# A change to a kernel

A Trainium2 kernel in raw Bass. Each change is traced through the code before it is run; then its result is given, and at the end why.

## The kernel

This version passes the check below. Parts that the changes do not touch are left out, as marked.

~~~python
from contextlib import ExitStack
import numpy as np
import concourse.bass as bass
from concourse import mybir
ALU = mybir.AluOpType
ACT = mybir.ActivationFunctionType
AX = mybir.AxisListType.X
F32 = mybir.dt.float32
F16 = mybir.dt.float16
BF16 = mybir.dt.bfloat16
P = 128
BATCH, SEQ, DIM = 16, 100, 512
TOK = BATCH * SEQ
KT = DIM // P
CB = 4
CH = CB * SEQ
NCH = BATCH // CB
# ... lines 18 to 20 left out
GROUPS = HEADS // 4
HID = 4 * DIM
HT = HID // P
# ... lines 24 to 30 left out
class Steps:
    def __init__(self, core, name, per=1, depth=0):
        self.sem, self.per, self.depth = core.sem(name), per, depth
    def start(self, engine):
        engine.sem_inc(self.sem, self.per * self.depth)
    def after(self, n, part=None):
        return n * self.per + self.depth * self.per + (self.per if part is None else part)
    def room(self, n):
        return n * self.per + self.per
class Slots:
    def __init__(self, core, name, slots, per, depth=0):
# ... lines 42 to 51 left out
    def sem(self, name):
        handle = self.sems.enter_context(self.nc.semaphore(name))
        if self.sems is not self.whole:
            self.early.append(handle)
        return handle
# ... lines 57 to 97 left out
class LayerNorm:
    def __init__(self, core, ctx, tag, group, banks=2):
        self.core, self.group, self.tag = core, group, tag
        self.stat, self.small = Steps(core, f"{tag}_stats", per=group), Steps(core, f"{tag}_small", per=12)
        self.rooted, self.normed = Steps(core, f"{tag}_rooted"), Steps(core, f"{tag}_normed")
        self.turned, self.hi = Steps(core, f"{tag}_turned", depth=2), Steps(core, f"{tag}_hi")
        self.lo = Steps(core, f"{tag}_lo", depth=max(banks, 1))
        self.st = core.sb(ctx, f"{tag}_st", [SEQ, group, 6], F32)
        self.t = core.sb(ctx, f"{tag}_t", [SEQ, 10, group], F32)
        if banks:
            self.take_buffers(ctx, banks)
    def take_buffers(self, ctx, banks):
# ... lines 110 to 115 stand in the diff
                                     ).then_inc(self.stat.sem, 1)
    def cols(self, ap, b):
        return ap[:, :, bass.ds(b * SEQ, SEQ)]
    def sums(self, p):
        return self.ps[p % self.nb][:, 0:KT * SEQ].rearrange("p (k s) -> p k s", k=KT)
    def statistics(self, dve, g, taken=False):
        if not taken:
            for j in range(self.group):
                self.moments(dve, g * self.group + j, j)
        self.before_root(dve, g)
        self.after_root(dve, g)
    def counted(self, dve, g, steps):
        def done(ins):
            steps[0] += 1
            ins.then_inc(self.small.sem, 1)
            dve.wait_ge(self.small.sem, self.small.after(g, steps[0]))
        return done
    def before_root(self, dve, g):
        nc, st = self.core.nc, self.st
        mean_sum, diff, m2, mean, d2, var = (self.t[:, k, :] for k in range(6))
        done = self.counted(dve, g, [0])
        dve.wait_ge(self.stat.sem, self.stat.after(g))
        done(nc.vector.tensor_tensor(mean_sum, st[:, :, 1], st[:, :, 4], ALU.add))
        done(nc.vector.tensor_tensor(diff, st[:, :, 1], st[:, :, 4], ALU.subtract))
        done(nc.vector.tensor_tensor(m2, st[:, :, 2], st[:, :, 5], ALU.add))
        done(nc.vector.tensor_scalar(mean, mean_sum, 0.5, None, ALU.mult))
        done(nc.vector.tensor_tensor(d2, diff, diff, ALU.mult))
        done(nc.vector.scalar_tensor_tensor(var, d2, DIM / 4.0, m2, ALU.mult, ALU.add))
        done(nc.vector.tensor_scalar(var, var, 1.0 / DIM, LN_EPS, ALU.mult, ALU.add))
    def after_root(self, dve, g):
        nc = self.core.nc
        var, std, r0, q, rstd = (self.t[:, k, :] for k in range(5, 10))
        done = self.counted(dve, g, [7])
        dve.wait_ge(self.rooted.sem, self.rooted.after(g))
        done(nc.vector.reciprocal(r0, std))
        done(nc.vector.tensor_tensor(q, r0, r0, ALU.mult))
        done(nc.vector.tensor_tensor(q, q, var, ALU.mult))
        done(nc.vector.tensor_scalar(q, q, -0.5, 1.5, ALU.mult, ALU.add))
        done(nc.vector.tensor_tensor(rstd, r0, q, ALU.mult))
    def root(self, act, g):
        act.wait_ge(self.small.sem, self.small.after(g, 7))
        self.core.nc.scalar.activation(self.t[:, 6, :], self.t[:, 5, :], ACT.Sqrt).then_inc(self.rooted.sem, 1)
    def norm(self, dve, b, p, j):
        dve.wait_ge(self.turned.sem, self.turned.room(b))
        row = self.core.x_rows[:, bass.ds(b, 1), :].rearrange("p b f -> p (b f)")
        self.core.nc.vector.tensor_scalar(self.h[:, p, :], row, self.t[:, 3, bass.ds(j, 1)],
                                          self.t[:, 9, bass.ds(j, 1)], ALU.subtract, ALU.mult
                                          ).then_inc(self.normed.sem, 1)
    def turn(self, pe, b, p):
        pe.wait_ge(self.normed.sem, self.normed.after(b))
        pe.wait_ge(self.lo.sem, self.lo.room(b))
        for k in range(KT):
            last = self.core.nc.tensor.transpose(self.ps[p % self.nb][:, k * SEQ:(k + 1) * SEQ],
                                                 self.h[:, p, k * P:(k + 1) * P], self.core.ident[0:SEQ, 0:SEQ])
        last.then_inc(self.turned.sem, 1)
    def high(self, act, b, p):
        act.wait_ge(self.turned.sem, self.turned.after(b))
        self.core.nc.scalar.activation(self.cols(self.core.hT_hi, b), self.sums(p), ACT.Copy).then_inc(self.hi.sem, 1)
    def low(self, dve, b, p):
        dve.wait_ge(self.hi.sem, self.hi.after(b))
        self.core.nc.vector.tensor_tensor(self.cols(self.core.hT_lo, b), self.sums(p), self.cols(self.core.hT_hi, b),
                                          ALU.subtract).then_inc(self.lo.sem, 1)
# ... lines 178 to 186 left out
    def start_pe(self, pe):
        self.turned.start(pe)
    def start_dve(self, dve):
        self.lo.start(dve)
def prepare(core, w):
    nc = core.nc
    core.gate = (w["gateT"], w["alpha"])
# ... lines 194 to 200 left out
    lat_turned, turned = Steps(core, "latent_turned", depth=2), Steps(core, "kv_turned", depth=2)
    hi, lo = Steps(core, "kv_hi", per=3), Steps(core, "kv_lo", per=3, depth=2)
# ... lines 203 to 221 left out
        ln = LayerNorm(core, ctx, "ln0", CB)
# ... lines 223 to 416 left out
class Ternary:
    D = 3
    def __init__(self, core, ctx):
        self.nc, self.core, D = core.nc, core, self.D
# ... lines 421 to 478 left out
def attention0(core, w_ternary, ln_next):
    nc = core.nc
    x, hT_hi, hT_lo = core.x_rows, core.hT_hi, core.hT_lo
# ... lines 482 to 496 left out
    with ExitStack() as ctx:
# ... lines 498 to 510 left out
        tb = core.banks(ctx, "t_bank", 2)
# ... lines 512 to 515 left out
        with nc.Block() as block:
# ... lines 517 to 537 left out
            def _(pe):
# ... lines 539 to 562 left out
                def scores(c, s, e):
                    bi, g = divmod(s, GROUPS)
# ... lines 565 to 575 left out
                def turn(c, s, u):
                    if u == 0:
                        pe.wait_ge(weighed.sem, weighed.after(c * STEPS + s))
                    pe.wait_ge(p_free.sem, p_free.after(c * STEPS + s - 1, u + 1))
                    for hh in range(4):
                        last = nc.tensor.transpose(pb[u][0:KEYT[u], hh * SEQ:(hh + 1) * SEQ],
                                                   pr[:, s % 3, hh, u * P:u * P + KEYT[u]],
                                                   core.ident[0:SEQ, 0:SEQ])
                    last.then_inc(p_turned.sem, 1)
                def values(c, s):
                    bi = s // GROUPS
# ... lines 587 to 640 left out
            def _(act):
# ... lines 642 to 654 left out
                def context_hi(c, s):
                    bi, g = divmod(s, GROUPS)
# ... lines 657 to 708 left out
            def _(dve):
# ... lines 710 to 724 left out
                def context_lo(c, s):
                    bi, g = divmod(s, GROUPS)
# ... lines 727 to 731 left out
                def add_rows(c, m):
                    dve.wait_ge(o_turned.sem, o_turned.after(c * KT + m))
                    rows = x[:, bass.ds(c * CB, CB), m * P:(m + 1) * P]
                    nc.vector.scalar_tensor_tensor(rows, tb[m % 2][0:SEQ, :].rearrange("p (b f) -> p b f", b=CB),
                                                   1.0 / N_SCALE, rows, ALU.mult, ALU.add).then_inc(t_free.sem, 1)
# ... lines 737 to 780 left out
SPLITS = PAIRS * SPLIT_PARTS // NCH
class ExpertSplit:
    D = 4
    def __init__(self, core, ctx):
        self.core, self.nc, D = core, core.nc, self.D
# ... lines 786 to 817 left out
    def hi(self, act, c, j):
        s, turn = j % self.D, c * (SPLITS // self.D) + j // self.D
# ... lines 820 to 823 left out
    def lo(self, dve, c, j):
        dve.wait_ge(self.hi_done.sem, self.hi_done.after(c * SPLITS + j))
        for (f, o), (_, hi) in zip(self.areas(j, 1), self.areas(j, 0)):
# ... lines 827 to 835 left out
def norm_and_load(core, ln):
    with ExitStack() as ctx:
        ln.take_buffers(ctx, 2)
        with core.nc.Block() as block:
            @block.sync
            def _(sp):
                half, up = (UNITS - HT) // 2, UNITS - HT
                for units, sem in ((slice(0, half), core.up_in), (slice(half, up), core.up_in),
# ... lines 844 to 857 left out
            def _(act):
                ln.root(act, 0)
                with act.Fori(0, BATCH // 2) as i:
# ... lines 861 to 867 stand in the diff
    gu = Steps(core, "gate_up_sum", depth=0)
    gated, act_hi = Steps(core, "gated"), Steps(core, "hidden_hi", depth=2)
    made, lo = Steps(core, "hidden_product", depth=2), Steps(core, "hidden_lo", depth=2)
    summed, squared = Steps(core, "square_sum"), Steps(core, "squared", depth=2)
    sq_turned, inv = Steps(core, "square_rows"), Steps(core, "inverse_rms", per=6)
    rooted, sq_free = Steps(core, "rms_rooted"), Steps(core, "squares_free", depth=1)
    d_sum, d_copied = Steps(core, "down_sum"), Steps(core, "down_copied", depth=2)
    d_turned, added = Steps(core, "down_turned"), Steps(core, "down_added", per=CB, depth=1)
    core.split_gu = nc.dram_tensor("split_gu", [PAIRS, P, KT, 2 * 2 * 2 * INTER], F16, kind="Internal").ap()
    core.split_d = nc.dram_tensor("split_d", [PAIRS, P, 2, 3 * DIM], F16, kind="Internal").ap()
    with ExitStack() as ctx:
# ... lines 879 to 886 left out
        ln = LayerNorm(core, ctx, "ln2", CB, banks=1)
# ... lines 888 to 890 left out
        r_ps = core.banks(ctx, "row_ps", 1)
# ... lines 892 to 894 left out
        with nc.Block() as block:
# ... lines 896 to 913 left out
            def _(pe):
                def up(c, t):
                    n = c * HT + t
                    pe.wait_ge(made.sem, made.room(n))
# ... lines 918 to 924 left out
                def squares(c):
                    pe.wait_ge(summed.sem, summed.after(c * HT + HT - 1))
                    pe.wait_ge(added.sem, added.after(c * KT - 1))
                    for bi in range(CB):
                        last = nc.tensor.matmul(r_ps[0][0:SEQ, bi:bi + 1], tot[:, bi * SEQ:(bi + 1) * SEQ],
                                                core.ones[:, :], start=True, stop=True)
# ... lines 931 to 941 stand in the diff
                                                    start=(k == 0 and a == 0), stop=(k == HT - 1 and a == 1))
                    last.then_inc(d_sum.sem, 1)
                def rows(c, m):
                    pe.wait_ge(d_copied.sem, d_copied.after(c * KT + m))
                    pe.wait_ge(added.sem, added.room(c * KT + m))
                    if m == 0:
                        pe.wait_ge(inv.sem, inv.after(c, 1))
                    for bi in range(CB):
                        last = nc.tensor.transpose(r_ps[0][0:SEQ, bi * P:(bi + 1) * P],
                                                   dT[:, m % 2, bi * SEQ:(bi + 1) * SEQ], core.ident[:, :])
                    last.then_inc(d_turned.sem, 1)
# ... lines 953 to 975 stand in the diff
                act_hi.start(act)
                squared.start(act)
                def gate(c, t):
                    n = c * HT + t
                    act.wait_ge(gu.sem, gu.after(n))
                    act.wait_ge(made.sem, made.room(n))
                    nc.scalar.activation(sg[:, t % 2, :], g_ps[t % 2][:, 0:CH], ACT.Silu).then_inc(gated.sem, 1)
                def high(c, t):
                    act.wait_ge(made.sem, made.after(c * HT + t))
                    nc.scalar.activation(hh[:, 0, t, :], hf[:, t % 2, :], ACT.Copy).then_inc(act_hi.sem, 1)
                def square(c, t):
                    n = c * HT + t
                    if t == 0:
                        act.wait_ge(sq_free.sem, sq_free.room(c))
                    elif t >= 2:
                        act.wait_ge(summed.sem, summed.after(n - 2))
                    nc.scalar.activation(sq[:, t % 2, :] if t else tot, hf[:, t % 2, :], ACT.Square
# ... lines 993 to 1007 stand in the diff
                    for m in range(KT):
                        act.wait_ge(d_sum.sem, d_sum.after(c * KT + m))
                        nc.scalar.activation(dT[:, m % 2, :], d_ps[m % 2][:, 0:CH], ACT.Copy).then_inc(d_copied.sem, 1)
                        if m == 0:
                            act.wait_ge(inv.sem, inv.after(c, 1))
                            nc.scalar.activation(r[:, 1, :], r[:, 0, :], ACT.Sqrt).then_inc(rooted.sem, 1)
                        for j in range(HT + 2 * m, HT + 2 * m + 2):
                            es.hi(act, c, j)
# ... lines 1016 to 1024 stand in the diff
                lo.start(dve)
                added.start(dve)
# ... lines 1027 to 1029 left out
                def product(c, t):
                    n = c * HT + t
                    dve.wait_ge(gated.sem, gated.after(n))
                    dve.wait_ge(act_hi.sem, act_hi.room(n))
                    dve.wait_ge(squared.sem, squared.room(n))
                    dve.wait_ge(lo.sem, lo.room(n))
                    nc.vector.scalar_tensor_tensor(hf[:, t % 2, :], sg[:, t % 2, :], H_SCALE, u_ps[t % 2][:, 0:CH],
                                                   ALU.mult, ALU.mult).then_inc(made.sem, 1)
                def low(c, t):
                    dve.wait_ge(act_hi.sem, act_hi.after(c * HT + t))
                    nc.vector.tensor_tensor(hh[:, 1, t, :], hf[:, t % 2, :], hh[:, 0, t, :], ALU.subtract
                                            ).then_inc(lo.sem, 1)
# ... lines 1042 to 1050 left out
                def inverse(c):
# ... lines 1052 to 1056 left out
                    v, root, y, z = (r[:, j, :] for j in range(4))
# ... lines 1058 to 1061 left out
                    dve.wait_ge(rooted.sem, rooted.after(c))
                    done(nc.vector.reciprocal(y, root))
                    done(nc.vector.tensor_tensor(z, y, y, ALU.mult))
# ... lines 1065 to 1111 stand in the diff
        self.free = [core.sem(f"{name}{k}_free") for k in range(n)]
        self.place = {use: divmod(k, n) for k, use in enumerate(order)}
        assert len(self.place) == len(order)
    def bank(self, use):
        return self.ps[self.place[use][1]]
    def sem(self, use):
        return self.free[self.place[use][1]]
    def before(self, use):
        return self.place[use][0]
    def after(self, use):
        return self.place[use][0] + 1
W1_Q, W1_KV, W1_O = 16.0, 64.0, 64.0
K_UP = 16.0
QK = 2 * KT
HQ = HEADS // KT
# ... lines 1127 to 1132 stand in the diff
        if 0 <= i < 2:
            return k, 2 * i
# ... lines 1135 to 1140 left out
def bank_uses():
    order = [("qk", 0, j) for j in range(QK)] + [("v", 0)]
    for s in range(LAST):
# ... lines 1144 to 1147 left out
        if s + 1 < BATCH:
            order += [("v", s + 1)]
        if c < NCH:
            order += [("qk", c, i)]
        if old:
# ... lines 1153 to 1158 stand in the diff
            order += [("ln", k * CB + j), ("ln", k * CB + j + 1)]
        order += [("logits", k) for k in logits_at(s)]
    return order
def attention1(core, ln_all):
# ... lines 1163 to 1165 left out
    core.mask = core.hT_lo[0:SEQ, 0, 0:BATCH * NEXP].rearrange("p (b e) -> p b e", e=NEXP)
# ... lines 1167 to 1172 left out
    turned, p_hi = Steps(core, "turned1", per=HQ), Steps(core, "p1_hi", per=HQ)
# ... lines 1174 to 1182 left out
    core.xtab = nc.dram_tensor("xtab", [ROWS, XCOLS], F32, kind="Internal").ap()
    core.acc = [nc.dram_tensor(f"acc{k}", [ROWS, DIM], F32, kind="Internal").ap() for k in range(2)]
# ... lines 1185 to 1191 left out
    with ExitStack() as ctx:
# ... lines 1193 to 1213 left out
        mx, den, total, best, empty, pick, first, norm = (per_tok[:, k, :] for k in range(8))
        row = core.sb(ctx, "row_parts", [SEQ, 2, 2, DIM], F16)
# ... lines 1216 to 1221 stand in the diff
            return ap.unsqueeze(2).to_broadcast([SEQ, CB, NEXP])
        def eight_of(ap):
# ... lines 1224 to 1228 left out
        def group(ap, j):
# ... lines 1230 to 1234 left out
        with nc.Block() as block:
            @block.sync
            def _(sp):
# ... lines 1238 to 1250 left out
                for k in range(NCH):
                    for m in range(KT):
                        sp.wait_ge(tb.sem(("rows", k, m)), tb.after(("rows", k, m)))
# ... lines 1254 to 1268 left out
            def _(pe):
                def take(use):
                    if tb.before(use):
                        pe.wait_ge(tb.sem(use), tb.before(use))
                    return tb.bank(use)
                def sum_up(out, terms):
                    for n, (w, a) in enumerate(terms):
                        last = nc.tensor.matmul(out, w, a, start=(n == 0), stop=(n == len(terms) - 1))
# ... lines 1277 to 1282 stand in the diff
                                 for w, a in ((0, core.hT_hi), (0, core.hT_lo), (1, core.hT_hi))]
                    else:
                        terms = [(wkv[:, w, 0, m], lat[:, a, s]) for w, a in ((0, 0), (0, 1), (1, 0))]
                    sum_up(bank[:, 0:CH], terms).then_inc(j_sum.sem, 1)
                def project_v(b):
                    bank = take(("v", b))
                    s = slice(b * SEQ, (b + 1) * SEQ)
                    terms = [(lat[:, a, s], wkv[:, w, 1, :]) for w, a in ((0, 0), (0, 1), (1, 0))]
                    sum_up(bank[0:SEQ, :], terms).then_inc(j_sum.sem, 1)
                def scores(b):
                    c, s = b // CB, slice(b % CB * SEQ, (b % CB + 1) * SEQ)
                    if b % CB == 0:
                        for j in (KT - 1, QK - 1):
                            pe.wait_ge(tb.sem(("qk", c, j)), tb.after(("qk", c, j)))
# ... lines 1297 to 1312 left out
                def turn(b, j):
                    if j == 0:
                        pe.wait_ge(weighed.sem, weighed.after(b))
                    bank = take(("turn", b, j))
                    for m in range(KT):
                        last = nc.tensor.transpose(bank[0:SEQ, m * SEQ:(m + 1) * SEQ], pr[:, b % 3, HQ * m + j, :],
                                                   core.ident[0:SEQ, 0:SEQ])
                    last.then_inc(turned.sem, 1)
                def values(b):
                    pb = take(("values", b))
                    pe.wait_ge(tb.sem(("v", b)), tb.after(("v", b)))
                    for j in range(HQ):
                        pe.wait_ge(tb.sem(("turn", b, j)), tb.after(("turn", b, j)))
# ... lines 1326 to 1333 left out
                def output(k, m):
                    pe.wait_ge(tb.sem(("values", k * CB + CB - 1)), tb.after(("values", k * CB + CB - 1)))
                    bank = take(("out", k, m))
                    terms = [(wo[:, w, n, m * P:(m + 1) * P], aT[:, k % 2, a, n, :]) for n in range(KT)
                             for w, a in ((0, 0), (0, 1), (1, 0))]
                    sum_up(bank[:, 0:CH], terms).then_inc(o_sum.sem, 1)
                def output_rows(k, m):
                    pe.wait_ge(tb.sem(("out", k, m)), tb.after(("out", k, m)))
                    bank = take(("rows", k, m))
# ... lines 1343 to 1346 left out
                def norm_turn(b):
                    pe.wait_ge(ln.normed.sem, ln.normed.after(b))
                    bank = take(("ln", b))
                    for k in range(KT):
# ... lines 1351 to 1356 stand in the diff
                        pe.wait_ge(tb.sem(("ln", b)), tb.after(("ln", b)))
                        s = slice(b * SEQ, (b + 1) * SEQ)
                        terms = [(a[:, k, s], gw[:, w, k, :]) for k in range(KT) for a, w in
                                 ((core.hT_hi, 0), (core.hT_lo, 0), (core.hT_hi, 1))]
# ... lines 1361 to 1366 stand in the diff
                        pe.wait_ge(w_lo, 2)
                    project_qk(0, j)
                project_v(0)
                for s in range(LAST):
# ... lines 1371 to 1380 left out
                        project_qk(c, i)
                    if old:
# ... lines 1383 to 1388 stand in the diff
                        output(k, m + 1)
                        output_rows(k, m)
# ... lines 1391 to 1398 left out
            def _(act):
                act.wait_ge(w_in, 64)
                for out, a, b, scale in ((wq, 0, KT, W1_Q), (wkv, 2 * KT, 2 * KT + 2, W1_KV), (wo, KT, 2 * KT, W1_O)):
                    nc.scalar.activation(out[:, 0], w_f[:, a:b, :], ACT.Copy, scale=scale).then_inc(w_hi, 1)
                act.wait_ge(g_in, 32)
                nc.scalar.activation(gw[:, 0], gf[:, :, :], ACT.Copy, scale=W2).then_inc(g_hi, 1)
# ... lines 1405 to 1425 left out
                def probs_high(b, j):
                    act.wait_ge(turned.sem, turned.after(b, j + 1))
                    nc.scalar.activation(group(pT[:, 0], j),
                                         tb.bank(("turn", b, j))[0:SEQ, 0:CH].rearrange("p (m k) -> p m k", m=KT),
                                         ACT.Copy).then_inc(p_hi.sem, 1)
# ... lines 1431 to 1436 left out
                def copy_out(k, m):
# ... lines 1438 to 1440 left out
                    nc.scalar.activation(oT[:, m % 2, :], tb.bank(("out", k, m))[:, 0:CH], ACT.Copy
                                         ).then_inc(tb.sem(("out", k, m)), 1)
                def norm_high(b):
                    act.wait_ge(ln.normed.sem, ln.normed.after(b))
                    if b >= 2:
                        act.wait_ge(row_saved[b % 2].sem, row_saved[b % 2].after(b // 2 - 1))
                    nc.scalar.activation(row[:, b % 2, 0, :], h[:, b % 2, :], ACT.Copy).then_inc(row_hi.sem, 1)
                    act.wait_ge(ln.turned.sem, ln.turned.after(b))
# ... lines 1449 to 1454 stand in the diff
                for s in range(LAST):
                    b, c, i = s - LAG, s // CB + 1, s % CB
# ... lines 1457 to 1466 left out
                        qk_high(c, i)
                    if old:
# ... lines 1469 to 1474 stand in the diff
                        if m:
                            ln.root(act, k)
# ... lines 1477 to 1483 left out
            def _(pool):
# ... lines 1485 to 1494 left out
                for s in range(LAST):
                    if s < BATCH:
                        normalise(s)
                    for k, j in norms_at(s):
                        row_low(k * CB + j)
# ... lines 1500 to 1505 stand in the diff
                    nc.vector.scalar_tensor_tensor(out[:, 1], w_f[:, a:b, :], scale, out[:, 0], ALU.mult, ALU.subtract
                                                   ).then_inc(w_lo, 1)
                dve.wait_ge(g_hi, 1)
                nc.vector.scalar_tensor_tensor(gw[:, 1], gf[:, :, :], W2, gw[:, 0], ALU.mult, ALU.subtract
                                               ).then_inc(g_lo, 1)
                def qk_low(c, j):
                    use = ("qk", c, j)
                    dve.wait_ge(j_hi.sem, j_hi.after(job_qk(c, j)))
                    nc.vector.scalar_tensor_tensor(qk_parts(c, j, 1), tb.bank(use)[:, 0:CH], qk_scale(j),
                                                   qk_parts(c, j, 0), ALU.mult, ALU.subtract).then_inc(tb.sem(use), 1)
                def v_low(b):
                    use = ("v", b)
                    dve.wait_ge(j_hi.sem, j_hi.after(job_v(b)))
                    nc.vector.scalar_tensor_tensor(v[:, b % 4, 1, :], tb.bank(use)[0:SEQ, :], K_UP / W1_KV,
                                                   v[:, b % 4, 0, :], ALU.mult, ALU.subtract).then_inc(tb.sem(use), 1)
# ... lines 1521 to 1542 left out
                def probs_low(b, j):
                    use = ("turn", b, j)
                    dve.wait_ge(p_hi.sem, p_hi.after(b, j + 1))
                    nc.vector.tensor_tensor(group(pT[:, 1], j),
                                            tb.bank(use)[0:SEQ, 0:CH].rearrange("p (m k) -> p m k", m=KT),
                                            group(pT[:, 0], j), ALU.subtract).then_inc(tb.sem(use), 1)
                def attended_low(b):
                    use = ("values", b)
                    dve.wait_ge(a_hi.sem, a_hi.after(b))
                    c, s = b // CB, slice(b % CB * SEQ, (b % CB + 1) * SEQ)
                    nc.vector.tensor_tensor(aT[:, c % 2, 1, :, s],
                                            tb.bank(use)[:, 0:CH].rearrange("p (m s) -> p m s", m=KT),
                                            aT[:, c % 2, 0, :, s], ALU.subtract).then_inc(tb.sem(use), 1)
                def add_rows(k, m):
                    use = ("rows", k, m)
                    dve.wait_ge(o_turned.sem, o_turned.after(k * KT + m))
                    rows = x[:, k * CB:(k + 1) * CB, m * P:(m + 1) * P]
                    nc.vector.scalar_tensor_tensor(rows, tb.bank(use)[0:SEQ, :].rearrange("p (b f) -> p b f", b=CB),
                                                   1.0 / (K_UP * W1_O), rows, ALU.mult, ALU.add
                                                   ).then_inc(tb.sem(use), 1)
                def norm_row(b):
                    if b >= 2:
                        dve.wait_ge(row_lo.sem, row_lo.after(b - 2))
                    ln.norm(dve, b, b % 2, b % CB)
                def norm_low(b):
                    use, s = ("ln", b), slice(b * SEQ, (b + 1) * SEQ)
                    dve.wait_ge(ln.hi.sem, ln.hi.after(b))
# ... lines 1570 to 1575 stand in the diff
                    ins.then_inc(chain.sem, 1)
                    dve.wait_ge(chain.sem, count[0])
# ... lines 1578 to 1584 left out
                def logits_shifted(c):
                    use = ("logits", c)
# ... lines 1587 to 1590 left out
                    dve.sem_inc(tb.sem(use), 1)
# ... lines 1592 to 1624 left out
                def weights(c):
# ... lines 1626 to 1631 left out
                    done(nc.vector.reciprocal(norm, norm))
                    tt(w, w, wide_of(norm), ALU.mult)
                    assert count[0] == (c + 1) * CHOICE_STEPS
# ... lines 1635 to 1640 stand in the diff
                    if s < BATCH:
                        peaks(s)
                        shift(s)
# ... lines 1644 to 1649 stand in the diff
                        norm_row(k * CB + j)
                        norm_row(k * CB + j + 1)
# ... lines 1652 to 1656 left out
                        qk_low(c, i)
                    if old:
# ... lines 1659 to 1664 stand in the diff
                        if m:
                            for n in range(KT):
                                dve.wait_ge(tb.sem(("rows", k, n)), tb.after(("rows", k, n)))
# ... lines 1668 to 1696 left out
NX, NACC, NO = 8, 2, 3
class ExpertWeights:
    def __init__(self, core, ctx):
        self.core, self.nc = core, core.nc
# ... lines 1701 to 1703 left out
        core, q, x, r = self.core, e // 2, e % 2, e % NB * RING
        d, h = r + 2 * GU_COLS, P // 2
        sem = self.w_in[e % NB].sem
# ... lines 1707 to 1716 left out
def route(core, t, ew, ln):
# ... lines 1718 to 1726 left out
    core.slots = core.sb(core.whole, "slot_rows", [P, TABLE], mybir.dt.int32)
    core.sources = core.sb(core.whole, "slot_sources", [P, TABLE], mybir.dt.int32)
    core.xg = core.sb(core.whole, "xg", [P, NX, XCOLS], F32)
    core.tile_tab = core.sb(core.whole, "tile_tab", [1, TABLE // GROUP, 3, GROUP], mybir.dt.int32)
    core.end_tab = core.sb(core.whole, "end_tab", [1, NEXP], mybir.dt.int32)
    core.ident_h = core.sb(core.whole, "ident_h", [P, P], F16)
    with ExitStack() as ctx:
# ... lines 1734 to 1747 left out
        room = core.sb(ctx, "tile_room", [P, 1], F32)
        after = core.sb(ctx, "tile_after", [NEXP, TILES], BF16)
# ... lines 1750 to 1918 left out
def experts(core, t, ew, out):
# ... lines 1920 to 1925 left out
    down, weighed = Steps(core, "down2", depth=1), Steps(core, "weighed2")
# ... lines 1927 to 1931 left out
    with ExitStack() as ctx:
# ... lines 1933 to 1938 left out
        rows = core.sb(ctx, "rows2", [P, NO, DIM], F32)
# ... lines 1940 to 1951 left out
        with nc.Block() as block:
# ... lines 1953 to 2000 left out
            def _(pe):
# ... lines 2002 to 2044 left out
                def downs(i):
# ... lines 2046 to 2048 left out
                    D = 2 * GU_COLS
# ... lines 2050 to 2074 left out
            def _(act):
# ... lines 2076 to 2082 left out
                def high(i):
                    act.wait_ge(made.sem, made.after(i))
                    if i >= 2:
                        act.wait_ge(h_turned.sem, h_turned.after(i - 2))
                    nc.scalar.activation(hc[:, i % 2, 0, :], hf[:, i % 2, :], ACT.Copy).then_inc(h_hi.sem, 1)
# ... lines 2088 to 2115 left out
            def _(dve):
# ... lines 2117 to 2128 left out
                def low(i):
                    dve.wait_ge(h_hi.sem, h_hi.after(i))
                    nc.vector.tensor_tensor(hc[:, i % 2, 1, :], hf[:, i % 2, :], hc[:, i % 2, 0, :], ALU.subtract
                                            ).then_inc(h_lo.sem, 1)
# ... lines 2133 to 2152 left out
        core = Core(nc, whole)
        core.kv_parts = nc.dram_tensor("kv_parts", [BATCH, P, 4 * 3 * DC], F16, kind="Internal").ap()
        core.lat_parts = nc.dram_tensor("lat_parts", [P, 2, TOK], F16, kind="Internal").ap()
        core.ternary = nc.dram_tensor("ternary", [P, UNITS, DIM], BF16, kind="Internal").ap()
        core.combine = nc.dram_tensor("combine", [NEXP, TOK], F32, kind="Internal").ap()
        core.x_rows = core.sb(whole, "x_rows", [SEQ, BATCH, DIM], F32)
        core.hT_hi = core.sb(whole, "hT_hi", [P, KT, TOK], F16)
        core.hT_lo = core.sb(whole, "hT_lo", [P, KT, TOK], F16)
        core.ident = core.sb(whole, "ident", [P, P], F32)
        core.ident_b = core.sb(whole, "ident_b", [P, P], BF16)
        core.gsum = core.sb(whole, "gsum", [P, P], BF16)
        core.unseen = core.sb(whole, "unseen", [SEQ, 4, SEQ], BF16)
        core.causal = core.sb(whole, "causal", [SEQ, 4, SEQ], BF16)
        core.ones = core.sb(whole, "ones", [P, 1], F32)
        core.made = core.sem("const_made")
        core.descend = core.sb(whole, "descend", [SEQ, NEXP], F32)
# ... lines 2169 to 2188 left out
        core.accT = core.sb(whole, "accT", [P, KT, TOK], F32)
# ... lines 2190 to 2193 left out
def laid_out(i):
    f = {k: np.asarray(v) for k, v in i.items()}
    def by_partition(v):
        n, rows, m = v.shape
# ... lines 2198 to 2230 left out
~~~

## The check

Each version is built for the chip and then run in the instruction-level simulator with its race detector on. The run must end, and the outputs must be finite and agree with the reference within bounds. A version can fail by a data race, a semaphore race, a deadlock, NaN or inf, wrong values, a read of memory that it has not written, or a refusal by the build. The simulator fills memory that was never written with NaN and refuses most reads of bytes that still belong to an earlier tile. The race detector takes semaphore waits and drains, with what follows from them, as order. Queue order serves between TensorE's matmuls and transposes, except in the row-tile case below; on another engine it does not order a compute instruction's write after an earlier compute instruction's read, whatever the distance. It also counts as data races, when nothing orders them, two engines on one PSUM bank and 32-partition quadrant, reads included; two matmuls from different row tiles of one tiling mode into one bank and quadrant; and two Pool instructions in which different Q7 cores both read or both write the same 16 partitions, the cores being counted from each operand's start partition. A wait on an engine's compute instruction covers its earlier compute instructions. Most reads of SBUF or PSUM bytes last written under another tensor's name are refused, padding included.

## Change 1, to the kernel above

~~~diff
--- before.py
+++ after.py
@@ -110,6 +110,8 @@
         self.nb, self.lo.depth = banks, banks
         self.h = self.core.sb(ctx, f"{self.tag}_h", [SEQ, 2, DIM], F32)
         self.ps = self.core.banks(ctx, f"{self.tag}_ps", banks)
+    def regroup(self, group):
+        self.group = self.stat.per = group
     def moments(self, dve, b, j):
         row = self.core.x_rows[:, bass.ds(b, 1), :].rearrange("p b f -> p (b f)")
         self.core.nc.vector.bn_stats(self.st[:, bass.ds(j, 1), :].rearrange("p j f -> p (j f)"), row
@@ -861,7 +863,7 @@
                     for p in range(2):
                         ln.high(act, i * 2 + p, p)
 H_SCALE = 16.0
-NORM_AT = (6, 8, 10, 12)
+NORM_AT, TURN_AT, LOW_AT = (6, 8, 10, 12), (8, 10, 12, 14), (9, 11, 13, 15)
 def ffn0(core, t):
     nc = core.nc
     x = core.x_rows
@@ -931,11 +933,10 @@
                     last.then_inc(sq_turned.sem, 1)
                 def down(c, m):
                     pe.wait_ge(core.down_in, 16)
-                    pe.wait_ge(lo.sem, lo.after(c * HT + HT - 2))
                     pe.wait_ge(d_copied.sem, d_copied.room(c * KT + m))
                     for k in range(HT):
-                        if k == HT - 1 and m == 0:
-                            pe.wait_ge(lo.sem, lo.after(c * HT + HT - 1))
+                        if m == 0 and (k == 0 or k >= HT - 4):
+                            pe.wait_ge(lo.sem, lo.after(c * HT + (k or HT - 5)))
                         for a in range(2):
                             last = nc.tensor.matmul(d_ps[m % 2][:, 0:CH],
                                                     core.wt[:, 2 * KT * HT // 4 + k, m * P:(m + 1) * P], hh[:, a, k, :],
@@ -953,23 +954,23 @@
                 def chunk(c, before):
                     for t in range(HT):
                         up(c, t)
-                        if before and t in NORM_AT:
-                            b = NORM_AT.index(t)
+                        if before and t == 0:
+                            rows(c - 1, KT - 1)
+                        if before and t in TURN_AT:
+                            b = TURN_AT.index(t)
                             ln.turn(pe, (c - 1) * CB + b, b % 2)
-                    for m in range(KT + 1):
-                        if m < KT:
-                            down(c, m)
+                    for m in range(KT):
+                        down(c, m)
                         if m == 0:
                             squares(c)
-                        if m >= 1:
+                        else:
                             rows(c, m - 1)
                 ln.start_pe(pe)
                 pe.wait_ge(core.up_in, 32)
                 chunk(0, False)
                 with pe.Fori(1, NCH) as c:
                     chunk(c, True)
-                for b in range(CB):
-                    ln.turn(pe, (NCH - 1) * CB + b, b % 2)
+                rows(NCH - 1, KT - 1)
             @block.scalar
             def _(act):
                 d_copied.start(act)
@@ -993,15 +994,15 @@
                                          ).then_inc(squared.sem, 1)
                 def chunk(c, before):
                     for t in range(HT + 1):
-                        if before and t == CB:
-                            ln.root(act, c - 1)
                         if t < HT:
                             gate(c, t)
                         if t >= 1:
                             high(c, t - 1)
                             square(c, t - 1)
-                        if before and t in NORM_AT:
-                            b = NORM_AT.index(t)
+                        if before and t == 4:
+                            ln.root(act, c - 1)
+                        if before and t in TURN_AT:
+                            b = TURN_AT.index(t)
                             ln.high(act, (c - 1) * CB + b, b % 2)
                         if t < HT:
                             es.hi(act, c, t)
@@ -1016,9 +1017,6 @@
                 chunk(0, False)
                 with act.Fori(1, NCH) as c:
                     chunk(c, True)
-                ln.root(act, NCH - 1)
-                for b in range(CB):
-                    ln.high(act, (NCH - 1) * CB + b, b % 2)
             @block.vector
             def _(dve):
                 made.start(dve)
@@ -1065,47 +1063,52 @@
                     done(nc.vector.tensor_tensor(z, z, v, ALU.mult))
                     done(nc.vector.tensor_scalar(z, z, -0.5 / H_SCALE, 1.5 / H_SCALE, ALU.mult, ALU.add))
                     done(nc.vector.tensor_tensor(y, y, z, ALU.mult))
+                def add_rows(c, m):
+                    dve.wait_ge(d_turned.sem, d_turned.after(c * KT + m))
+                    for bi in range(CB):
+                        rows = x[:, bass.ds(c * CB + bi, 1), m * P:(m + 1) * P].rearrange("p b f -> p (b f)")
+                        nc.vector.scalar_tensor_tensor(rows, r_ps[0][0:SEQ, bi * P:(bi + 1) * P],
+                                                       r[:, 2, bi:bi + 1], rows, ALU.mult, ALU.add
+                                                       ).then_inc(added.sem, 1)
                 def chunk(c, before):
-                    if before:
-                        dve.wait_ge(added.sem, added.after(c * KT - 1))
                     for t in range(HT + 1):
-                        if before and t < CB:
-                            ln.moments(dve, (c - 1) * CB + t, t)
-                        if before and t == CB:
-                            ln.statistics(dve, c - 1, taken=True)
-                        if before and t in NORM_AT:
-                            b = NORM_AT.index(t)
-                            ln.norm(dve, (c - 1) * CB + b, b % 2, b)
+                        if before and t == 1:
+                            add_rows(c - 1, KT - 1)
+                        if before and t in LOW_AT:
+                            b = LOW_AT.index(t)
+                            ln.low(dve, (c - 1) * CB + b, b % 2)
                         if t < HT:
                             product(c, t)
                         if t >= 1:
                             low(c, t - 1)
-                        if before and t in NORM_AT:
-                            ln.low(dve, (c - 1) * CB + b, b % 2)
-                        if 1 <= t:
                             es.lo(dve, c, t - 1)
                             add_square(c, t - 1)
+                        if before and t in (1, 2):
+                            if t == 1:
+                                dve.wait_ge(added.sem, added.after(c * KT - 1))
+                            for b in (2 * t - 2, 2 * t - 1):
+                                ln.moments(dve, (c - 1) * CB + b, b)
+                        if before and t == 3:
+                            ln.before_root(dve, c - 1)
+                        if before and t == 5:
+                            ln.after_root(dve, c - 1)
+                        if before and t in NORM_AT:
+                            b = NORM_AT.index(t)
+                            ln.norm(dve, (c - 1) * CB + b, b % 2, b)
                     inverse(c)
                     for m in range(KT):
                         if m:
                             for j in range(HT + 2 * m - 2, HT + 2 * m):
                                 es.lo(dve, c, j)
-                        dve.wait_ge(d_turned.sem, d_turned.after(c * KT + m))
-                        for bi in range(CB):
-                            rows = x[:, bass.ds(c * CB + bi, 1), m * P:(m + 1) * P].rearrange("p b f -> p (b f)")
-                            nc.vector.scalar_tensor_tensor(rows, r_ps[0][0:SEQ, bi * P:(bi + 1) * P],
-                                                           r[:, 2, bi:bi + 1], rows, ALU.mult, ALU.add
-                                                           ).then_inc(added.sem, 1)
+                        if m < KT - 1:
+                            add_rows(c, m)
                     for j in range(SPLITS - 2, SPLITS):
                         es.lo(dve, c, j)
                 chunk(0, False)
                 with dve.Fori(1, NCH) as c:
                     chunk(c, True)
+                add_rows(NCH - 1, KT - 1)
                 dve.wait_ge(added.sem, added.after(NCH * KT - 1))
-                ln.statistics(dve, NCH - 1)
-                for b in range(CB):
-                    ln.norm(dve, (NCH - 1) * CB + b, b % 2, b)
-                    ln.low(dve, (NCH - 1) * CB + b, b % 2)
 class Banks:
     def __init__(self, core, ctx, name, n, order):
         self.ps = core.banks(ctx, name, n)
@@ -1127,6 +1130,7 @@
 OWN = HQ - 1
 LAG = 2
 LAST = BATCH + LAG + 4
+NORM2_FROM = 2
 def pair_at(s, first, last):
     for k in range(NCH):
         i = s - (last if k == NCH - 1 else (k + 1) * CB + first)
@@ -1153,6 +1157,8 @@
             order += [("values", b)]
         if c < NCH:
             order += [("qk", c, KT + i)]
+        if 0 <= s - NORM2_FROM < CB:
+            order += [("ln2", BATCH - CB + s - NORM2_FROM)]
         for k, m in outs_at(s):
             order += [("out", k, m), ("out", k, m + 1), ("rows", k, m), ("rows", k, m + 1)]
         for k, j in norms_at(s):
@@ -1216,6 +1222,8 @@
         h = core.sb(ctx, "ln3_h", [SEQ, 2, DIM], F32)
         ln = LayerNorm(core, ctx, "ln3c", CB, banks=0)
         ln.h = h
+        ln2 = ln_all
+        ln2.regroup(CB)
         sbank = ctx.enter_context(nc.psum_tensor("s1_banks", [P, HQ, 512], F32))
         tb = Banks(core, ctx, "t1_bank", 4, bank_uses())
         def wide_of(ap):
@@ -1277,6 +1285,9 @@
                     return last
                 def project_qk(c, j):
                     bank = take(("qk", c, j))
+                    if (c, j) == (NCH - 1, 0):
+                        for b in range(BATCH - CB, BATCH):
+                            pe.wait_ge(tb.sem(("ln2", b)), tb.after(("ln2", b)))
                     m, s = slice((j % KT) * P, (j % KT + 1) * P), slice(c * CH, (c + 1) * CH)
                     if j < KT:
                         terms = [(wq[:, w, k, m], a[:, k, s]) for k in range(KT)
@@ -1351,6 +1362,13 @@
                         last = nc.tensor.transpose(bank[:, k * SEQ:(k + 1) * SEQ], h[:, b % 2, k * P:(k + 1) * P],
                                                    core.ident[0:SEQ, 0:SEQ])
                     last.then_inc(ln.turned.sem, 1)
+                def norm2_turn(b):
+                    pe.wait_ge(ln2.normed.sem, ln2.normed.after(b - (BATCH - CB)))
+                    bank = take(("ln2", b))
+                    for k in range(KT):
+                        last = nc.tensor.transpose(bank[:, k * SEQ:(k + 1) * SEQ], h[:, b % 2, k * P:(k + 1) * P],
+                                                   core.ident[0:SEQ, 0:SEQ])
+                    last.then_inc(ln2.turned.sem, 1)
                 def logit_sums(c):
                     bank = take(("logits", c))
                     for b in range(c * CB, (c + 1) * CB):
@@ -1361,6 +1379,7 @@
                         last = sum_up(bank[0:SEQ, (b % CB) * NEXP:(b % CB + 1) * NEXP], terms)
                     last.then_inc(logits.sem, 1)
                 ln.start_pe(pe)
+                ln2.start_pe(pe)
                 pe.wait_ge(w_lo, 1)
                 for j in range(QK):
                     if j == KT:
@@ -1383,6 +1402,8 @@
                         values(b)
                     if c < NCH:
                         project_qk(c, KT + i)
+                    if 0 <= s - NORM2_FROM < CB:
+                        norm2_turn(BATCH - CB + s - NORM2_FROM)
                     for k, m in outs_at(s):
                         pe.wait_ge(w_lo, 3)
                         output(k, m)
@@ -1449,6 +1470,12 @@
                     nc.scalar.activation(core.hT_hi[:, :, b * SEQ:(b + 1) * SEQ],
                                          tb.bank(("ln", b))[:, 0:KT * SEQ].rearrange("p (k s) -> p k s", k=KT), ACT.Copy
                                          ).then_inc(ln.hi.sem, 1)
+                def norm2_high(b):
+                    act.wait_ge(ln2.turned.sem, ln2.turned.after(b - (BATCH - CB)))
+                    nc.scalar.activation(core.hT_hi[:, :, b * SEQ:(b + 1) * SEQ],
+                                         tb.bank(("ln2", b))[:, 0:KT * SEQ].rearrange("p (k s) -> p k s", k=KT),
+                                         ACT.Copy).then_inc(ln2.hi.sem, 1)
+                ln2.root(act, 0)
                 for j in range(QK):
                     qk_high(0, j)
                 v_high(0)
@@ -1469,6 +1496,8 @@
                         attended_high(b)
                     if c < NCH:
                         qk_high(c, KT + i)
+                    if 0 <= s - NORM2_FROM < CB:
+                        norm2_high(BATCH - CB + s - NORM2_FROM)
                     for k, m in outs_at(s):
                         copy_out(k, m)
                         copy_out(k, m + 1)
@@ -1500,6 +1529,9 @@
                         row_low(k * CB + j + 1)
             @block.vector
             def _(dve):
+                for b in range(CB):
+                    ln2.moments(dve, BATCH - CB + b, b)
+                ln2.before_root(dve, 0)
                 for n, (out, a, b, scale) in enumerate(((wq, 0, KT, W1_Q), (wkv, 2 * KT, 2 * KT + 2, W1_KV),
                                                         (wo, KT, 2 * KT, W1_O))):
                     dve.wait_ge(w_hi, n + 1)
@@ -1570,6 +1602,17 @@
                     nc.vector.tensor_tensor(core.hT_lo[:, :, s],
                                             tb.bank(use)[:, 0:KT * SEQ].rearrange("p (k s) -> p k s", k=KT),
                                             core.hT_hi[:, :, s], ALU.subtract).then_inc(tb.sem(use), 1)
+                def norm2_row(j):
+                    if j >= 2:
+                        dve.wait_ge(ln2.turned.sem, ln2.turned.room(j))
+                    nc.vector.tensor_scalar(h[:, j % 2, :], x[:, BATCH - CB + j, :], ln2.t[:, 3, j:j + 1],
+                                            ln2.t[:, 9, j:j + 1], ALU.subtract, ALU.mult).then_inc(ln2.normed.sem, 1)
+                def norm2_low(b):
+                    use, s = ("ln2", b), slice(b * SEQ, (b + 1) * SEQ)
+                    dve.wait_ge(ln2.hi.sem, ln2.hi.after(b - (BATCH - CB)))
+                    nc.vector.tensor_tensor(core.hT_lo[:, :, s],
+                                            tb.bank(use)[:, 0:KT * SEQ].rearrange("p (k s) -> p k s", k=KT),
+                                            core.hT_hi[:, :, s], ALU.subtract).then_inc(tb.sem(use), 1)
                 count = [0]
                 def done(ins):
                     count[0] += 1
@@ -1635,6 +1678,7 @@
                 for j in range(QK):
                     qk_low(0, j)
                 v_low(0)
+                ln2.after_root(dve, 0)
                 for s in range(LAST):
                     b, c, i = s - LAG, s // CB + 1, s % CB
                     old = 0 <= b < BATCH
@@ -1644,6 +1688,8 @@
                     if old:
                         for j in range(HQ):
                             probs_low(b, j)
+                    if 0 <= s - NORM2_FROM < CB:
+                        norm2_row(s - NORM2_FROM)
                     for k, j in norms_at(s):
                         if j == 0:
                             ln.after_root(dve, k)
@@ -1659,6 +1705,8 @@
                         attended_low(b)
                     if c < NCH:
                         qk_low(c, KT + i)
+                    if 0 <= s - NORM2_FROM < CB:
+                        norm2_low(BATCH - CB + s - NORM2_FROM)
                     for k, m in outs_at(s):
                         add_rows(k, m)
                         add_rows(k, m + 1)
~~~

### Trace

1. Hunks in order.
- `regroup` sets `self.group` and `self.stat.per`.
- `NORM_AT` gains `TURN_AT`, `LOW_AT`.
- `down` splits its `lo` waits (buffer `hh`).
- The ffn0 PE chunk defers `rows(c-1, KT-1)` (`r_ps`, `dT`) and moves `ln.turn`. The tail norm is dropped.
- ACT moves `ln.root` and `ln.high`, and drops its tail.
- DVE gains `add_rows`, reorders the norm, and drops its tail.
- `bank_uses` gains four `("ln2", b)` uses.
- attention1 takes `ln2 = ln_all`, calls `ln2.regroup(CB)`, and adds moments, root, row, turn, high and low for batches 12 to 15 (`ln2.st`, `ln2.t`, `h`, `hT_hi`, `hT_lo`, `t1_bank`).

2. `down`: for m = 0, k = 0 waits `lo.after(c*HT + (k or HT - 5))`. HT = 16, so that is index 11, covering k = 0..11. Then k = 12..15 each wait for their own index. For m > 0 the waits of m = 0 precede on PE. `hh` is overwritten in the next chunk only after ACT has waited `d_sum` for m = 3. DVE's `low` follows `act_hi`, so it inherits that. Closed.

3. Deferred `rows(c-1, 3)`. With c = 1 it waits `d_copied.after(3)` and `added.room(3)` = 16, which is 4 from the start plus three groups of 4. DVE's `add_rows(0, 0..2)` provides them in chunk 0. PE issues it after `up(1, 0)`, and DVE consumes it at t = 1 on `d_turned.after(3)`. `squares(1)` waits `added.after(3)` = 20, so `r_ps` is not overwritten early. `r[:, 2]` is rewritten by `inverse(1)` only after DVE's wait on `added.after(c*KT - 1)`. Is `dT` slot 1 overwritten early? ACT's m = 1 copy waits a `d_sum` from a `down` that PE issues after these rows, and a wait on an engine's compute instruction covers its earlier compute instructions. Closed.

4. Does the ffn0 norm pipeline cycle? DVE does moments at t = 1, 2 and `before_root` at 3; ACT does the root at 4; DVE does `after_root` at 5 and the first norm at the end of 6. PE turns at 8, ACT high runs at 8, DVE low at the start of 9. The second turn, at 10, needs `lo.room(1)` = 2, which is the start of 1 plus the low at 9. The third norm, at the end of 10, needs `turned.room(2)` = 3, which is the start of 2 plus the turn at 8. Nothing waits on a later item of its own chain. `hT` columns of c-1 are overwritten after `turned`, a PE instruction later than every `up(c-1, ·)`. Closed.

5. The ring in attention1. `("ln2", 12..15)` enter the order after `("qk", c, KT + i)` at s = 2..5, and PE calls `norm2_turn` at the same place. `norm2_low` adds the one increment per use. DVE issues `norm2_row` before the bank is needed and `norm2_low` after `qk_low(c, KT + i)`, like PE and ACT. `project_qk(3, 0)` runs at s = 8 and waits on all four lows; later jobs follow it on PE. Closed.

6. `h` is shared with the ln3 path. `norm2_row(2)` waits `turned.room(2)` = 3: the `start_pe` of 2 plus one turn. Rows 0 and 1 are first uses. `norm_row(0)` of ln3 waits only on its own `turned`, but the low of batch 15, if earlier on DVE, has waited `hi`, behind every ln2 turn. Group 0's `values` end at s = 5 (LAG = 2), and its output and norms come after. Closed as far as the printed lines go. The x rows read by `norm2_row` are written by group 3's `add_rows` much later, after those DVE waits.

7. Statistics of `ln2`. The constructor fixes the sizes: `self.st = core.sb(ctx, f"{tag}_st", [SEQ, group, 6], F32)` and `self.t` as `[SEQ, 10, group]`. `regroup` changes `group` and `stat.per` only; the tensors keep their width. `ln2.regroup(CB)` has a purpose only where the width was not CB. The name `ln_all`, and `norm_and_load`'s one `ln.root(act, 0)` for a loop over all BATCH, suggest an object of group BATCH = 16. Its construction is left out.

8. With width 16, the new `for b in range(CB): ln2.moments(dve, BATCH - CB + b, b)` writes `st` rows j = 0..3. `stat` reaches 4 and `stat.after(0)` = 4, so the wait is met. The next instruction is `tensor_tensor(mean_sum, st[:, :, 1], st[:, :, 4], ALU.add)`. Its middle slice is open, so it reads all 16 rows. Who writes rows 4..15 under that name? No printed line of attention1 does: its moments for the later norm go to the separate "ln3c" object of group CB. `before_root`, `root` and `after_root` have no slice by `self.group` either.

9. Could an earlier use of the same object have filled rows 4..15? That would be the object already normalised before ffn0. Its semaphores would then carry one pass: `stat` at 16, `small` at 12, `rooted` at 1. The new `stat.after(0)` = 4, `small.after(0, 7)` = 7 and `rooted.after(0)` = 1 would be met at once, unless an unseen line clears them. Then DVE reads would not be ordered behind their writers. So reuse rescues the bytes but spoils the order. A fresh object, which the local names `ln3c` and `ln3_h` suggest, keeps the order but leaves 12 of 16 rows unwritten.

10. Do the unused columns matter? `norm2_row` picks columns `j` = 0..3 of `t`, so NaN in columns 4..15 would not reach the output. But the read itself is of never-written bytes, or of another tensor's bytes if the space was reused, and the check refuses that.

11. Operands of the new code: `norm2_row` takes fp32 [SEQ, 1] pointer scalars from `ln2.t`. `norm2_low` has one PSUM input and one SBUF input, which the Trainium skill allows (at most one PSUM tensor input on VectorE). ACT reads PSUM and writes fp16 to SBUF. All are legal.

12. Weighing. The ffn0 reordering, ring, buffers and operands close. The remaining fault is `before_root` on a tensor that `regroup` does not narrow. It is the first statistics arithmetic of attention1's DVE stream, so it is met at once on any schedule if `ln_all` is a fresh BATCH-wide object. A reused object would show a race instead. The forecast is a read of unwritten `st` rows; the uncertainty lies in the left-out construction of `ln_all`.

Verdict before the run: it reads memory that it has not written, or goes out of bounds (chance of passing: 30 in 100).

### Result

The version read memory that it had not written, or went out of bounds.

~~~text
RuntimeError: Attempt to read data for sbuf tensor ln3_st (id: 18) accessed memory that's partially uninitialized
~~~

## Trying a fix

Step 8 found it: `ln3_st` is `self.st` of `ln2`, named by its tag, likely built BATCH wide. Moments fill rows 0 to 3; `before_root` reads every row. `self.t` has the same slip, so `regroup` must narrow both, which covers `root` and `after_root` too.

~~~diff
--- before.py
+++ after.py
@@ -113,4 +113,5 @@
     def regroup(self, group):
         self.group = self.stat.per = group
+        self.st, self.t = self.st[:, 0:group, :], self.t[:, :, 0:group]
     def moments(self, dve, b, j):
         row = self.core.x_rows[:, bass.ds(b, 1), :].rearrange("p b f -> p (b f)")
~~~

After `regroup(CB)` the open slices of `before_root`, `root` and `after_root` cover four columns, the ones that the moments fill, and `norm2_row` picks only columns 0 to 3. No space, semaphore count or instruction is added. The risks are slicing a slice of a tensor, a left-out later user of `ln_all` at full width, and a second fault in the new `ln2` ring that the early stop hid. The traced orders close, so passing is likely. Chance of passing: 84 in 100.

The patched version passed the check.

The run confirms that narrowing both tensors is enough, and shows no second fault in the new `ln2` steps; the patched version was not run on a chip. The patch cures the fault: the arithmetic now covers only the filled rows. It gives up no overlap and no part of the change. Slicing inside `before_root`, `after_root` and `root` would be another place. The BATCH width is a guess at a left-out line, marked likely; the run does not prove it.

## Why change 1 failed

The rule comes from the check: most reads of SBUF or PSUM bytes that the program has not written, or has last written under another tensor's name, are refused, whether or not the result is used later. Before the change no `regroup` existed, so `self.group` was the constructed width: `statistics` filled rows over `range(self.group)`, and the `taken=True` call of ffn0 came after `moments` for all its CB rows.

On a chip (not run) the extra columns would be computed elementwise from stale bytes, and `norm2_row` uses only columns 0 to 3 of `ln2.t`. By the code only the checker objects.

The trace in hindsight. The forecast was right, and by the real cause. Step 8 decided it, and it holds.

Recounted: `stat.after(0)` = 4, `added.room(3)` = 16, `added.after(3)` = 20, `turned.room(2)` = 3.

Step 7's width of 16, and with it "12 of 16 rows" in step 9, rested on an inference about the left-out construction of `ln_all`. The runs confirm rows left unwritten, but not their number. The message also settles step 9's alternative: no earlier pass had filled those rows. The race suspected there for a reused object is not in the patched version, which ran under the race detector.

Step 6 hedged on left-out lines, and the failing run does not test it; the patched version keeps those lines and showed no race.

To carry over. When a change lowers a group count on an object whose tensors were sized at construction, check every open slice of those tensors against the rows that the smaller loop writes.
